# A change to a kernel

A Trainium2 kernel in raw Bass. Each change is traced through the code before it is run; then its result is given, and at the end why.

## The inputs

From the reference program:

~~~python
kernel_name = 'mk_conv_preact_d2_conv_nchw1024_r2_9e8e17'
~~~

The reference program's inputs, by name, type and shape:

~~~text
x: float32 [16, 512, 32, 32]
L0_conv_W: float32 [8, 64, 576]
L0_conv_b: float32 [8, 64]
L1_conv_conv1_w: float32 [128, 512]
L1_conv_conv1_b: float32 [128]
L1_conv_bn1_g: float32 [128]
L1_conv_bn1_b: float32 [128]
L1_conv_bn1_m: float32 [128]
L1_conv_bn1_v: float32 [128]
L1_conv_off_w: float32 [18, 128, 3, 3]
L1_conv_off_b: float32 [18]
L1_conv_dconv_w: float32 [128, 128, 3, 3]
L1_conv_dconv_b: float32 [128]
L1_conv_bn2_g: float32 [128]
L1_conv_bn2_b: float32 [128]
L1_conv_bn2_m: float32 [128]
L1_conv_bn2_v: float32 [128]
L1_conv_conv2_w: float32 [512, 128]
L1_conv_conv2_b: float32 [512]
L1_conv_bn3_g: float32 [512]
L1_conv_bn3_b: float32 [512]
L1_conv_bn3_m: float32 [512]
L1_conv_bn3_v: float32 [512]
~~~

## The kernel

This version passes the check below. Parts that the changes do not touch are left out, as marked.

~~~python
import concourse.bass as bass
from concourse import mybir
from contextlib import ExitStack
def build_program(nc, x, w_group, b_group, w_in, w_off, b_off, w_def, w_out, bn, eye, fold, blocks, offset_fold,
                  grid, tables, out):
    f32, f16, i32, u32 = mybir.dt.float32, mybir.dt.float16, mybir.dt.int32, mybir.dt.uint32
    ALU = mybir.AluOpType
    ACT = mybir.ActivationFunctionType
    IMAGES, CHANNELS, HEIGHT, WIDTH = 16, 512, 32, 32
    PIX = HEIGHT * WIDTH
    HALF = PIX // 2
    HROWS = HEIGHT // 2
    QUADS = CHANNELS // 128
    GROUPS = 8
    GIN = CHANNELS // GROUPS
    TAPS = 9
    PITCH = WIDTH + 2
    PLANE = PITCH * (HEIGHT + 2)
    TILES = 9
    ROWS = TILES * 128
    HPLANE = PITCH * (HEIGHT + 3)
    NDX = ROWS + PITCH
    CH = 128
    OFFS = 2 * TAPS
    CHUNKS = 2 * TAPS
    SHIFT = 2
    RING = 3
    TBUFS = 3
    PER = 4
    ROW = 4 * CH
    COLS = PIX // GIN
    EPS = 1e-5
    ctx = ExitStack()
    with ctx:
        def sb(name, shape, dt):
            return ctx.enter_context(nc.sbuf_tensor("sb_" + name, shape, dt))
        def sem(name):
            return ctx.enter_context(nc.semaphore(name))
# ... lines 39 to 67 left out
        bn_s = sb("bn_s", [128, 6], f32)
        bn_t = sb("bn_t", [128, 6], f32)
# ... lines 70 to 74 left out
        gs2 = sb("gs2", [128, QUADS, 6], f32)
        h_bias = sb("h_bias", [128, 1], f32)
# ... lines 77 to 86 left out
        banks = [ctx.enter_context(nc.psum_tensor(f"bank{n}", [128, 512], f32)) for n in range(8)]
# ... lines 88 to 92 left out
        shift_ps = small_ps[:, 32:33]
# ... lines 94 to 110 left out
        var1_done = sem("var1_done")
        root1_done = sem("root1_done")
        scale1_done = sem("scale1_done")
        norm1_done = sem("norm1_done")
        low1_done = sem("low1_done")
        stats2_done = sem("stats2_done")
        agg2_chain = sem("agg2_chain")
        mean2_done = sem("mean2_done")
        read2_done = sem("read2_done")
        chain2 = sem("chain2")
        var2_done = sem("var2_done")
        root2_done = sem("root2_done")
        scale2_done = sem("scale2_done")
        w1_done = sem("w1_done")
        shift_done = sem("shift_done")
        bias_done = sem("bias_done")
        conv_done = sem("conv_done")
        conv_out = sem("conv_out")
        shuf_done = sem("shuf_done")
# ... lines 130 to 138 left out
        off_done = sem("off_done")
        off_out = sem("off_out")
        offT_done = sem("offT_done")
# ... lines 142 to 155 left out
        N_CONSTS = 14
        def count(per, image, n):
            total = image * per + n
            return max(total, 0) if isinstance(image, int) else total
        def run(eng, step):
            for t in (-2, -1, 0, 1):
                step(t, t % 2, t >= 1, t >= 0, t >= -1, True)
            with eng.Fori(1, IMAGES // 2 - 1) as j:
                for u in (0, 1):
                    step(2 * j + u, u, True, True, True, True)
            step(IMAGES - 2, 0, True, True, True, False)
            step(IMAGES - 1, 1, True, True, False, False)
            step(IMAGES, 0, True, False, False, False)
        UNITS = [
            [("c", 0, 0), ("c", 0, 1)], [("c", 1, 0), ("c", 1, 1)], [("s", 0, 0), ("c", 2, 0)],
            [("s", 0, 1), ("c", 2, 1)], [("c", 3, 0), ("c", 3, 1)], [("s", 1, 0), ("c", 4, 0)],
            [("s", 1, 1), ("c", 4, 1)], [("c", 5, 0), ("c", 5, 1)], [("s", 2, 0), ("c", 6, 0)],
            [("s", 2, 1), ("c", 6, 1)], [("c", 7, 0), ("c", 7, 1)], [("s", 3, 0)], [("s", 3, 1)],
        ] + [[]] * 5
        IN_CONV = {11: (0, 1), 12: (2,), 13: (3,)}
        TABLE_SLOTS = {14: range(0, 2), 15: range(2, 5), 16: range(5, 8), 17: range(8, 9)}
        SUM_SLOTS = (2, 3, 4, 5)
        APPLY_SLOTS = (8, 9, 10, 12)
        def plane(ap, row, col, nrows):
            v = ap[:, row * PITCH:(row + nrows) * PITCH]
            return v.rearrange("p (r c) -> p r c", c=PITCH)[:, :, col:col + WIDTH]
        block = ctx.enter_context(nc.Block())
        @block.sync
        def _(sp):
            sp.wait_ge(zeroed, 1)
            for dst, src in ((raw_wg[0:64, :], w_group), (raw_wg[64:128, :], w_group), (bias0[0:64, :], b_group),
                             (w1[:, :], w_in), (raw_wo, w_off), (bias_off[0:OFFS, :], b_off), (wd[:, :], w_def),
                             (w2[:, :], w_out), (bn_sb[:, :, :], bn), (eye_sb[:, :], eye), (fold_sb[:, :], fold),
                             (blocks_sb[:, :], blocks), (ofold_sb[:, :], offset_fold), (grid_sb[:, :], grid)):
                sp.dma_start(dst, src).then_inc(consts_in, 16)
            def step(t, u, tail, b, a2, a1):
                last, nxt, new = t - 1, t + 1, t + 2
                def store(image, half, q):
                    sp.wait_ge(sum_done, count(2 * QUADS, image, half * QUADS + q + 1))
                    dst = out[bass.ds(image, 1), q].rearrange("a p n -> (a p) n")
                    sp.dma_start(dst[:, half * HALF:(half + 1) * HALF], res[:, q, :]).then_inc(stored[q], 16)
                if a1:
                    sp.wait_ge(mid_done, count(2 * QUADS, t, 2 * QUADS))
                    for q in range(QUADS):
                        sp.dma_start(x_in[:, u, q, :], x[bass.ds(new, 1), q].rearrange("a p n -> (a p) n"))\
                          .then_inc(x_loaded[u][q], 16)
                for q in range(QUADS if tail else 0):
                    store(last, 1, q)
                for s in range(CHUNKS):
                    for m in TABLE_SLOTS.get(s, ()) if a2 else ():
                        sp.wait_ge(tile_out, count(TILES, nxt, m + 1))
                        sp.dma_start(tables[(u + 1) % 2][m * 128:(m + 1) * 128, :], table_sb[:, m % TBUFS, :])\
                          .then_inc(tile_stored[m % TBUFS], 16)
                    if b and 0 <= s - SHIFT - 2 - TAPS + 1 < QUADS:
                        store(t, 0, s - SHIFT - 2 - TAPS + 1)
            run(sp, step)
            for q in range(QUADS):
                sp.wait_ge(stored[q], 16 * IMAGES * 2)
        @block.gpsimd
        def _(pool):
            def step(t, u, tail, b, a2, a1):
                if not b:
                    return
                pool.wait_ge(pos_done, count(1, t, 1))
                for n in range(TBUFS):
                    pool.wait_ge(tile_stored[n], count(16 * TILES // TBUFS, t, 16 * TILES // TBUFS))
                for c in range(CHUNKS):
                    half, k = divmod(c, TAPS)
                    pool.wait_ge(val_done, count(CHUNKS, t, c - RING + 1))
                    pool.sem_inc(pool_passed, 1)
                    for i in range(PER):
                        pool.indirect_dma_start(
                            out=rows[:, (c % RING) * PER + i, :], out_offset=None, in_=tables[u],
                            in_offset=bass.IndirectOffsetOnAxis(
                                ap=ridx[:, u, half * PER + i, k:k + 1].bitcast(u32), axis=0),
                        ).then_inc(gathered[c % RING], 16)
            run(pool, step)
        @block.scalar
        def _(act):
# ... lines 235 to 244 left out
            def step(t, u, tail, b, a2, a1):
                last, nxt, new = t - 1, t + 1, t + 2
                pn = (u + 1) % 2
                def chunk_at(s, lag):
                    v = s - SHIFT - lag
                    if v >= 0:
                        return (t, v) if b else (None, None)
                    return (last, v + CHUNKS) if tail and v + CHUNKS >= 0 else (None, None)
                def value_out(image, c):
                    act.wait_ge(valT_done, count(CHUNKS, image, c + 1))
                    act.wait_ge(def_done, count(CHUNKS, image, c - 1))
                    nc.scalar.activation(valT[:, c % 2, :], valT_ps[c % 2][:, :], ACT.Copy).then_inc(val_out, 1)
                def deform_out(image, half):
                    act.wait_ge(def_done, count(CHUNKS, image, TAPS * (half + 1)))
                    act.wait_ge(out_done, count(2 * QUADS, image, half * QUADS))
                    nc.scalar.activation(mid[:, :], def_ps[:, :], ACT.Identity, bias=bn_t[:, 1:2],
                                         scale=bn_s[:, 1:2]).then_inc(d_out, 1)
                def relu_out(image, half, q):
                    act.wait_ge(out_done, count(2 * QUADS, image, half * QUADS + q + 1))
                    act.wait_ge(stored[q], count(32, image, 16 * half))
                    nc.scalar.activation(res[:, q, :], out_ps[:, :], ACT.Relu, bias=bn_t[:, 2 + q:3 + q],
                                         scale=bn_s[:, 2 + q:3 + q]).then_inc(relu_done, 1)
                def conv_to_sbuf(g, half):
                    act.wait_ge(conv_done, count(2 * GROUPS, nxt, 2 * g + half + 1))
                    act.wait_ge(shuf_done, count(2 * QUADS, nxt, 2 * ((g - 3) // 2) + 2 if g >= 3 else 0))
                    if g == 2:
                        act.wait_ge(offT_done, count(1, nxt, 0))
                    nc.scalar.activation(conv_sb[:, g % 3, half * HALF:(half + 1) * HALF], pair_ps[half][:, :],
                                         ACT.Identity, bias=bias0[:, g:g + 1]).then_inc(conv_out, 1)
                def sums1_of(q):
                    act.wait_ge(x_loaded[u][q], (new - u) * 8 + 16)
                    if q == 0:
                        act.wait_ge(low1_done, count(2 * QUADS, new, 0))
                        act.wait_ge(mean1_done, count(1, new, 0))
                    for n, func in enumerate((ACT.Identity, ACT.Square)):
                        act.wait_ge(sums_done, count(2 * QUADS, new, 2 * q + n))
                        nc.scalar.activation(norm1[:, :], x_in[:, u, q, :], func,
                                             accum_out=sums1[:, n, q:q + 1]).then_inc(sums_done, 1)
                def apply1(q):
                    act.wait_ge(scale1_done, count(1, new, 1))
                    act.wait_ge(low1_done, count(2 * QUADS, new, 2 * q))
                    nc.scalar.activation(norm1[:, :], x_in[:, u, q, :], ACT.Identity, bias=gs1[:, 4, q:q + 1],
                                         scale=gs1[:, 3, q:q + 1]).then_inc(norm1_done, 1)
                    act.wait_ge(conv_done, count(2 * GROUPS, nxt, 4 * q + 4))
                    for e in (0, 1):
                        p = slice(64 * e, 64 * e + 64)
                        nc.scalar.activation(
                            plane(split1[p, 2 * q + e, :], 1, 1, HEIGHT),
                            x_in[p, u, q, :].rearrange("p (r c) -> p r c", c=WIDTH), ACT.Identity,
                            bias=gs1[p, 4, q:q + 1], scale=gs1[p, 3, q:q + 1]).then_inc(norm1_done, 1)
                def root2(q):
                    act.wait_ge(var2_done, count(QUADS, nxt, q + 1))
                    nc.scalar.activation(gs2[:, q, 2:3], gs2[:, q, 1:2], ACT.Sqrt, bias=eps_sb[:, 0:1])\
                      .then_inc(root2_done, 1)
                def scale_w1(q):
                    act.wait_ge(scale2_done, count(QUADS, nxt, q + 1))
                    act.wait_ge(in_done, count(2, nxt, 0))
                    w = slice(q * CH, (q + 1) * CH)
                    nc.scalar.activation(w1_norm[:, w], w1[:, w], ACT.Identity, scale=gs2[:, q, 3:4])\
                      .then_inc(w1_done, 1)
                def h_out():
                    act.wait_ge(bias_done, count(1, nxt, 1))
                    act.wait_ge(tile_done, count(TILES, nxt, 0))
                    act.wait_ge(h_low, count(1, nxt, 0))
                    act.wait_ge(diff_done, count(3, nxt, 0))
                    for half in (0, 1):
                        act.wait_ge(in_done, count(2, nxt, half + 1))
                        nc.scalar.activation(
                            plane(h_sb[:, :], 1 + half * HROWS, 1, HROWS),
                            pair_ps[half][:, :].rearrange("p (r c) -> p r c", c=WIDTH), ACT.Relu,
                            bias=h_bias[:, 0:1], scale=bn_s[:, 0:1]).then_inc(h_done, 1)
                    act.wait_ge(h_done, count(2, nxt, 2))
                    act.wait_ge(off_done, count(2, nxt, 0))
                    nc.scalar.activation(h_split[:, 0, :], h_sb[:, :], ACT.Copy).then_inc(h_high, 1)
                def tile_to_sbuf(m):
                    act.wait_ge(tile_done, count(TILES, nxt, m + 1))
                    act.wait_ge(tile_stored[m % TBUFS], count(16 * TILES // TBUFS, nxt, 16 * (m // TBUFS)))
                    nc.scalar.activation(table_sb[:, m % TBUFS, :], shuf_ps[:, :], ACT.Copy).then_inc(tile_out, 1)
                def offsets_out(half):
                    act.wait_ge(off_done, count(2, nxt, half + 1))
                    act.wait_ge(offT_done, count(1, nxt, 0))
                    nc.scalar.activation(offs_sb[:, half * HALF:(half + 1) * HALF], pair_ps[half][0:2 * OFFS, :],
                                         ACT.Identity, bias=bias_off[0:2 * OFFS, 0:1]).then_inc(off_out, 1)
                for s in range(CHUNKS):
                    image, c = chunk_at(s, 2)
                    if image is not None and c % TAPS == TAPS - 1:
                        deform_out(image, c // TAPS)
                    convs = [unit for unit in UNITS[s] if unit[0] == "c"] if a2 else []
                    if convs:
                        conv_to_sbuf(*convs[0][1:])
                    if a2 and s in (5, 8, 11, 13):
                        root2((5, 8, 11, 13).index(s))
                    if a2 and s in (6, 9, 12, 14):
                        if s < 13:
                            scale_w1((6, 9, 12).index(s))
                    if a1 and s == 7:
                        act.wait_ge(var1_done, count(1, new, 1))
                        nc.scalar.activation(gs1[:, 2, :], gs1[:, 1, :], ACT.Sqrt, bias=eps_sb[:, 0:1])\
                          .then_inc(root1_done, 1)
                    image, c = chunk_at(s, 0)
                    if image is not None:
                        value_out(image, c)
                    if a2 and s == 13:
                        scale_w1(3)
                    if a2 and s == 14:
                        h_out()
                    for m in TABLE_SLOTS.get(s, ()) if a2 else ():
                        tile_to_sbuf(m)
                        if m == 4:
                            offsets_out(0)
                    if a1 and s in SUM_SLOTS:
                        sums1_of(SUM_SLOTS.index(s))
                    if a1 and s in APPLY_SLOTS:
                        apply1(APPLY_SLOTS.index(s))
                    for unit in convs[1:]:
                        conv_to_sbuf(*unit[1:])
                    for q in range(QUADS):
                        image, c = chunk_at(s, 2 + q)
                        if image is not None and c % TAPS == TAPS - 1:
                            relu_out(image, c // TAPS, q)
                    if a2 and s == CHUNKS - 1:
                        offsets_out(1)
            run(act, step)
        @block.vector
        def _(dve):
            nc.vector.memset(bias0[:, :], 0.0)
            nc.vector.memset(bias_off[:, :], 0.0).then_inc(zeroed, 1)
            nc.vector.memset(split1[:, :, :].rearrange("p a b -> p (a b)").bitcast(f32), 0.0)
            nc.vector.memset(h_sb[:, :], 0.0)
            nc.vector.memset(eps_sb[:, :], EPS).then_inc(zeroed, 1)
            dve.wait_ge(bn_sqrt, 1)
            nc.vector.reciprocal(bn_t[:, :], bn_tmp[:, :]).then_inc(bn_chain, 1)
            dve.wait_ge(bn_chain, 1)
            nc.vector.tensor_tensor(bn_s[:, :], bn_t[:, :], bn_sb[:, :, 0], ALU.mult)
            nc.vector.tensor_tensor(bn_tmp[:, :], bn_sb[:, :, 4], bn_sb[:, :, 2], ALU.subtract).then_inc(bn_chain, 1)
            dve.wait_ge(bn_chain, 2)
            nc.vector.tensor_tensor(bn_t[:, :], bn_tmp[:, :], bn_s[:, :], ALU.mult).then_inc(bn_chain, 1)
            dve.wait_ge(bn_chain, 3)
            nc.vector.tensor_tensor(bn_t[:, :], bn_t[:, :], bn_sb[:, :, 1], ALU.add).then_inc(bn_chain, 1)
            dve.wait_ge(w_high, 1)
            for g in range(GROUPS):
# ... lines 386 to 389 left out
            def step(t, u, tail, b, a2, a1):
                last, nxt, new = t - 1, t + 1, t + 2
                pn = (u + 1) % 2
                def chunk_at(s, lag):
                    v = s - SHIFT - lag
                    if v >= 0:
                        return (t, u, v) if b else (None, None, None)
                    return (last, pn, v + CHUNKS) if tail and v + CHUNKS >= 0 else (None, None, None)
                def interpolate(image, parity, c):
                    half, k = divmod(c, TAPS)
                    first = (c % RING) * PER
                    dve.wait_ge(gathered[c % RING],
                                count(16 * PER * CHUNKS // RING, image, 16 * PER * (c // RING + 1)))
                    for i in range(PER):
                        r = rows[:, first + i, :]
                        op = nc.vector.scalar_tensor_tensor(
                            r[:, 0:2 * CH], r[:, 2 * CH:4 * CH], frac[:, parity, half * PER + i, k, 0:1],
                            r[:, 0:2 * CH], ALU.mult, ALU.add)
                    op.then_inc(lerp_y, 1)
                    dve.wait_ge(valT_done, count(CHUNKS, image, c - 1))
                    dve.wait_ge(lerp_y, count(CHUNKS, image, c + 1))
                    for i in range(PER):
                        r = rows[:, first + i, :]
                        op = nc.vector.scalar_tensor_tensor(
                            val[:, c % 2, i * CH:(i + 1) * CH], r[:, CH:2 * CH],
                            frac[:, parity, half * PER + i, k, 1:2], r[:, 0:CH], ALU.mult, ALU.add)
                    op.then_inc(val_done, 1)
                def add_residual(image, parity, half, q):
                    dve.wait_ge(relu_done, count(2 * QUADS, image, half * QUADS + q + 1))
                    nc.vector.tensor_tensor(res[:, q, :], res[:, q, :],
                                            x_mid[:, parity, q, half * HALF:(half + 1) * HALF], ALU.add)\
                      .then_inc(sum_done, 1)
                def variance1():
                    dve.wait_ge(mean1_done, count(1, new, 1))
                    nc.vector.tensor_scalar(gs1[:, 0:2, :].rearrange("p a b -> p (a b)"), stat1_ps, 1.0 / PIX, None,
                                            ALU.mult).then_inc(read1_done, 1)
                    dve.wait_ge(read1_done, count(1, new, 1))
                    nc.vector.tensor_tensor(gs1[:, 5, :], gs1[:, 0, :], gs1[:, 0, :], ALU.mult).then_inc(chain1, 1)
                    dve.wait_ge(chain1, count(2, new, 1))
                    nc.vector.tensor_tensor(gs1[:, 1, :], gs1[:, 1, :], gs1[:, 5, :], ALU.subtract)\
                      .then_inc(var1_done, 1)
                def scale1():
                    dve.wait_ge(root1_done, count(1, new, 1))
                    nc.vector.reciprocal(gs1[:, 3, :], gs1[:, 2, :]).then_inc(chain1, 1)
                    dve.wait_ge(chain1, count(2, new, 2))
                    nc.vector.scalar_tensor_tensor(gs1[:, 4, :], gs1[:, 0, :], -1.0, gs1[:, 3, :], ALU.mult,
                                                   ALU.mult).then_inc(scale1_done, 1)
                def low1(q):
                    for e in (0, 1):
                        p, o = slice(64 * e, 64 * e + 64), slice(64 - 64 * e, 128 - 64 * e)
                        dve.wait_ge(norm1_done, count(3 * QUADS, new, 3 * q + e + 2))
                        nc.vector.tensor_tensor(
                            plane(split1[o, 2 * q + e, :], 1, 1, HEIGHT),
                            norm1[p, :].rearrange("p (r c) -> p r c", c=WIDTH),
                            plane(split1[p, 2 * q + e, :], 1, 1, HEIGHT), ALU.subtract).then_inc(low1_done, 1)
                def add_shuffled(q, half):
                    dve.wait_ge(shuf_done, count(2 * QUADS, nxt, 2 * q + half + 1))
                    dve.wait_ge(sum_done, count(2 * QUADS, last, half * QUADS + q + 1))
                    h = slice(half * HALF, (half + 1) * HALF)
                    nc.vector.tensor_tensor(x_mid[:, pn, q, h], shuf_ps[:, :], x_in[:, pn, q, h], ALU.add)\
                      .then_inc(mid_done, 1)
                def statistics2(q):
                    dve.wait_ge(mid_done, count(2 * QUADS, nxt, 2 * q + 2))
                    for a in (0, 1):
                        op = nc.vector.bn_stats(raw2[:, a, :], x_mid[:, pn, q, a * HALF:(a + 1) * HALF])
                    op.then_inc(agg2_chain, 1)
                    dve.wait_ge(agg2_chain, count(2 * QUADS, nxt, 2 * q + 1))
                    dve.sem_inc(dve_passed, 1)
                    nc.vector.bn_aggr(mv2[:, q, :], raw2[:, :, :]).then_inc(agg2_chain, 1)
                    dve.wait_ge(agg2_chain, count(2 * QUADS, nxt, 2 * q + 2))
                    nc.vector.scalar_tensor_tensor(mv2[:, q, 1:2], mv2[:, q, 0:1], mv2[:, q, 0:1], mv2[:, q, 1:2],
                                                   ALU.mult, ALU.add).then_inc(stats2_done, 1)
                def variance2(q):
                    dve.wait_ge(mean2_done, count(QUADS, nxt, q + 1))
                    nc.vector.tensor_copy(gs2[:, q, 0:2], stat2_ps[:, 2 * q:2 * q + 2]).then_inc(read2_done, 1)
                    dve.wait_ge(read2_done, count(QUADS, nxt, q + 1))
                    nc.vector.tensor_tensor(gs2[:, q, 5:6], gs2[:, q, 0:1], gs2[:, q, 0:1], ALU.mult)\
                      .then_inc(chain2, 1)
                    dve.wait_ge(chain2, count(2 * QUADS, nxt, 2 * q + 1))
                    nc.vector.tensor_tensor(gs2[:, q, 1:2], gs2[:, q, 1:2], gs2[:, q, 5:6], ALU.subtract)\
                      .then_inc(var2_done, 1)
                def scale2(q):
                    dve.wait_ge(root2_done, count(QUADS, nxt, q + 1))
                    nc.vector.reciprocal(gs2[:, q, 3:4], gs2[:, q, 2:3]).then_inc(chain2, 1)
                    dve.wait_ge(chain2, count(2 * QUADS, nxt, 2 * q + 2))
                    nc.vector.scalar_tensor_tensor(gs2[:, q, 4:5], gs2[:, q, 0:1], -1.0, gs2[:, q, 3:4], ALU.mult,
                                                   ALU.mult).then_inc(scale2_done, 1)
                def differences():
                    dve.wait_ge(h_high, count(1, nxt, 1))
                    nc.vector.tensor_tensor(h_split[:, 1, :], h_sb[:, :], h_split[:, 0, :], ALU.subtract)\
                      .then_inc(h_low, 1)
                    dve.wait_ge(tile_done, count(TILES, nxt, 0))
                    nc.vector.tensor_tensor(dx, h_sb[:, 1:NDX + 1], h_sb[:, 0:NDX], ALU.subtract)\
                      .then_inc(diff_done, 1)
                    nc.vector.tensor_tensor(dy, h_sb[:, PITCH:PITCH + ROWS], h_sb[:, 0:ROWS], ALU.subtract)\
                      .then_inc(diff_done, 1)
                    dve.wait_ge(diff_done, count(3, nxt, 1))
                    nc.vector.tensor_tensor(dxy, dx[:, PITCH:PITCH + ROWS], dx[:, 0:ROWS], ALU.subtract)\
                      .then_inc(diff_done, 1)
                def coordinates():
                    dve.wait_ge(offT_done, count(1, t, 1))
                    nc.vector.tensor_tensor(pos[:, :], offT_ps[:, :], grid_sb[:, :], ALU.add).then_inc(pos_chain, 1)
                    dve.wait_ge(pos_chain, count(8, t, 1))
                    nc.vector.tensor_scalar(pos[:, :], pos[:, :], -1.0, float(HEIGHT), ALU.max, ALU.min)\
                      .then_inc(pos_chain, 1)
                    dve.wait_ge(pos_chain, count(8, t, 2))
                    nc.vector.tensor_copy(posi[:, :], pos[:, :]).then_inc(pos_chain, 1)
                    dve.wait_ge(pos_chain, count(8, t, 3))
                    nc.vector.tensor_copy(posf[:, :], posi[:, :]).then_inc(pos_chain, 1)
                    dve.wait_ge(pos_chain, count(8, t, 4))
                    nc.vector.tensor_tensor(posg[:, :], posf[:, :], pos[:, :], ALU.is_gt).then_inc(pos_chain, 1)
                    dve.wait_ge(pos_chain, count(8, t, 5))
                    nc.vector.tensor_tensor(posf[:, :], posf[:, :], posg[:, :], ALU.subtract).then_inc(pos_chain, 1)
                    dve.wait_ge(pos_chain, count(8, t, 6))
                    nc.vector.tensor_scalar(posf[:, :], posf[:, :], float(HEIGHT - 1), None, ALU.min)\
                      .then_inc(pos_chain, 1)
                    dve.wait_ge(pos_chain, count(8, t, 7))
                    yx = posf[:, :].rearrange("p (a b c) -> p a b c", b=TAPS, c=2)
                    row = posg[:, 0:8 * TAPS].rearrange("p (a b) -> p a b", b=TAPS)
                    nc.vector.scalar_tensor_tensor(row, yx[:, :, :, 0], float(PITCH), yx[:, :, :, 1], ALU.mult,
                                                   ALU.add).then_inc(pos_chain, 1)
                    dve.wait_ge(pos_chain, count(8, t, 8))
                    nc.vector.tensor_scalar(ridx[:, u, :, :], row, float(PITCH + 1), None, ALU.add)
                    nc.vector.tensor_tensor(frac[:, u, :, :, :].rearrange("p a b c -> p (a b c)"), pos[:, :],
                                            posf[:, :], ALU.subtract).then_inc(pos_done, 1)
                for s in range(CHUNKS):
                    image, parity, c = chunk_at(s, 0)
                    if image is not None:
                        interpolate(image, parity, c)
                    if b and s == 0:
                        coordinates()
                    if a2 and s == 14:
                        differences()
                    if a2 and s in (5, 8, 11):
                        variance2((5, 8, 11).index(s))
                    if a2 and s in (6, 9, 12, 13):
                        scale2((6, 9, 12, 13).index(s))
                    if a2 and s == 13:
                        dve.wait_ge(shift_done, count(1, nxt, 1))
                        nc.vector.tensor_scalar(h_bias[:, :], shift_ps, bn_s[:, 0:1], bn_t[:, 0:1], ALU.mult, ALU.add)\
                          .then_inc(bias_done, 1)
                    if a1 and s == 7:
                        variance1()
                    if a1 and s == 8:
                        scale1()
                    if a1 and s - 1 in APPLY_SLOTS:
                        low1(APPLY_SLOTS.index(s - 1))
                    for q in range(QUADS):
                        image, parity, c = chunk_at(s, 2 + q)
                        if image is not None and c % TAPS == TAPS - 1:
                            add_residual(image, parity, c // TAPS, q)
                    for unit in UNITS[s] if a2 else []:
                        if unit[0] == "s":
                            add_shuffled(*unit[1:])
                            if unit[2] == 1:
                                statistics2(unit[1])
                    if a2 and s == 12:
                        variance2(3)
            run(dve, step)
        @block.tensor
        def _(pe):
            pe.wait_ge(w_low, 1)
            def step(t, u, tail, b, a2, a1):
                last, nxt, new = t - 1, t + 1, t + 2
                pn = (u + 1) % 2
                def chunk_at(s, lag):
                    v = s - SHIFT - lag
                    if v >= 0:
                        return (t, v) if b else (None, None)
                    return (last, v + CHUNKS) if tail and v + CHUNKS >= 0 else (None, None)
                def transpose_values(image, c):
                    pe.wait_ge(val_done, count(CHUNKS, image, c + 1))
                    pe.wait_ge(val_out, count(CHUNKS, image, c - 1))
                    for i in range(PER):
                        op = nc.tensor.transpose(valT_ps[c % 2][:, i * CH:(i + 1) * CH],
                                                 val[:, c % 2, i * CH:(i + 1) * CH], eye_sb[:, :])
                    op.then_inc(valT_done, 1)
                def deform(image, c):
                    half, k = divmod(c, TAPS)
                    pe.wait_ge(val_out, count(CHUNKS, image, c + 1))
                    if k == 0:
                        pe.wait_ge(d_out, count(2, image, half))
                    nc.tensor.matmul(def_ps[:, :], wd[:, k * CH:(k + 1) * CH], valT[:, c % 2, :], start=k == 0,
                                     stop=k == TAPS - 1).then_inc(def_done, 1)
                def out_conv(image, half, q):
                    if q == 0:
                        pe.wait_ge(d_out, count(2, image, half + 1))
                    pe.wait_ge(relu_done, count(2 * QUADS, image, half * QUADS + q))
                    nc.tensor.matmul(out_ps[:, :], w2[:, q * 128:(q + 1) * 128], mid[:, :], start=True, stop=True)\
                      .then_inc(out_done, 1)
                def mean1():
                    pe.wait_ge(sums_done, count(2 * QUADS, new, 2 * QUADS))
                    if a2:
                        pe.wait_ge(read2_done, count(QUADS, nxt, 1))
                    nc.tensor.matmul(stat1_ps, blocks_sb[:, :], sums1[:, :, :].rearrange("p a b -> p (a b)"),
                                     start=True, stop=True).then_inc(mean1_done, 1)
                def mean2(q):
                    pe.wait_ge(stats2_done, count(QUADS, nxt, q + 1))
                    if q == 0:
                        pe.wait_ge(pos_done, count(1, nxt, 0))
                    elif q == 1 and a1:
                        pe.wait_ge(read1_done, count(1, new, 1))
                    else:
                        pe.wait_ge(read2_done, count(QUADS, nxt, q))
                    nc.tensor.matmul(stat2_ps[:, 2 * q:2 * q + 2], blocks_sb[:, :], mv2[:, q, :], start=True,
                                     stop=True).then_inc(mean2_done, 1)
                def group_conv(g, half):
                    pe.wait_ge(low1_done, count(2 * QUADS, nxt, g + 1))
                    n = 2 * g + half
                    if n >= 2:
                        pe.wait_ge(conv_out, count(2 * GROUPS, nxt, n - 1))
                    else:
                        pe.wait_ge(off_out, count(2, nxt, 0))
                    for k in range(TAPS):
                        ky, kx = divmod(k, 3)
                        op = nc.tensor.matmul(pair_ps[half][:, :], wg[:, g, k, :],
                                              plane(split1[:, g, :], ky + half * HROWS, kx, HROWS),
                                              start=k == 0, stop=k == TAPS - 1)
                    op.then_inc(conv_done, 1)
                def shuffle(q, half):
                    pe.wait_ge(conv_out, count(2 * GROUPS, nxt, 4 * q + 4))
                    if q == half == 0:
                        pe.wait_ge(tile_out, count(TILES, nxt, 0))
                    else:
                        pe.wait_ge(mid_done, count(2 * QUADS, nxt, 2 * q + half))
                    for e in (0, 1):
                        for jj in range(COLS // 2):
# ... lines 617 to 621 left out
                    op.then_inc(shuf_done, 1)
                def in_conv(q):
                    pe.wait_ge(w1_done, count(QUADS, nxt, q + 1))
                    for half in (0, 1):
                        if q == 0:
                            pe.wait_ge(conv_out, count(2 * GROUPS, nxt, 2 * GROUPS - 1 + half))
                        op = nc.tensor.matmul(pair_ps[half][:, :], w1_norm[:, q * CH:(q + 1) * CH],
                                              x_mid[:, pn, q, half * HALF:(half + 1) * HALF], start=q == 0,
                                              stop=q == QUADS - 1)
                        if q == QUADS - 1:
                            op.then_inc(in_done, 1)
                def shift_product():
                    pe.wait_ge(scale2_done, count(QUADS, nxt, QUADS))
                    for q in range(QUADS):
                        op = nc.tensor.matmul(shift_ps, w1[:, q * CH:(q + 1) * CH], gs2[:, q, 4:5], start=q == 0,
                                              stop=q == QUADS - 1)
                    op.then_inc(shift_done, 1)
                def table_tile(m):
                    pe.wait_ge(tile_out, count(TILES, nxt, m))
                    if m == 0:
                        pe.wait_ge(mid_done, count(2 * QUADS, nxt, 2 * QUADS))
                        pe.wait_ge(diff_done, count(3, nxt, 3))
                    r = slice(m * 128, (m + 1) * 128)
                    for i, src in enumerate((h_sb[:, r], dx[:, r], dy[:, r], dxy[:, r])):
                        op = nc.tensor.transpose(shuf_ps[:, i * CH:(i + 1) * CH], src, eye_sb[:, :])
                    op.then_inc(tile_done, 1)
                def offset_conv(m):
                    for n in range(4 * m, 4 * m + 4):
                        half, r = divmod(n, 2 * TAPS)
                        k, part = divmod(r, 2)
                        ky, kx = divmod(k, 3)
                        if n == 0:
                            pe.wait_ge(h_high, count(1, nxt, 1))
                            pe.wait_ge(h_low, count(1, nxt, 1))
                        op = nc.tensor.matmul(pair_ps[half][0:2 * OFFS, :], wo[:, k, :],
                                              plane(h_split[:, part, :], ky + half * HROWS, kx, HROWS),
                                              start=r == 0, stop=r == 2 * TAPS - 1)
                        if r == 2 * TAPS - 1:
                            op.then_inc(off_done, 1)
                def transpose_offsets():
                    pe.wait_ge(off_out, count(2, t, 2))
                    for i in range(8):
                        op = nc.tensor.matmul(offT_ps[:, i * OFFS:(i + 1) * OFFS], offs_sb[:, i * 128:(i + 1) * 128],
                                              ofold_sb[:, :], start=True, stop=True)
                    op.then_inc(offT_done, 1)
                for s in range(CHUNKS):
                    if b and s == 0:
                        transpose_offsets()
                    units = UNITS[s] if a2 else []
                    for unit in units[:1]:
                        (group_conv if unit[0] == "c" else shuffle)(*unit[1:])
                    if a2 and s == 13:
                        shift_product()
                    early = 1 if s > 14 else 0
                    if a2 and s in TABLE_SLOTS and early:
                        m = TABLE_SLOTS[s][0]
                        offset_conv(m)
                        table_tile(m)
                    image, c = chunk_at(s, 0)
                    if image is not None:
                        transpose_values(image, c)
                    if a2 and s in (4, 7, 10):
                        mean2(s // 3 - 1)
                    if a1 and s == 6:
                        mean1()
                    for q in range(QUADS):
                        image, c = chunk_at(s, 2 + q)
                        if image is not None and c % TAPS == TAPS - 1:
                            out_conv(image, c // TAPS, q)
                    for unit in units[1:]:
                        (group_conv if unit[0] == "c" else shuffle)(*unit[1:])
                    if a2:
                        for q in IN_CONV.get(s, ()):
                            in_conv(q)
                    if a2 and s == 12:
                        mean2(3)
                    if a2 and s in TABLE_SLOTS:
                        for m in TABLE_SLOTS[s][early:]:
                            offset_conv(m)
                            table_tile(m)
                    image, c = chunk_at(s, 1)
                    if image is not None:
                        deform(image, c)
            run(pe, step)
def constants():
    import numpy as np
    eye = np.eye(128, dtype=np.float32)
    fold = np.concatenate([np.eye(64, dtype=np.float32)] * 2)
    blocks = np.kron(np.eye(8, dtype=np.float32), np.full((16, 16), 1 / 16, np.float32))
# ... lines 711 to 718 left out
def kernel(x, L0_conv_W, L0_conv_b, L1_conv_conv1_w, L1_conv_conv1_b, L1_conv_bn1_g, L1_conv_bn1_b, L1_conv_bn1_m,
# ... lines 720 to 725 left out
    def wide(*vectors):
        return np.stack([np.asarray(v).reshape(-1, 128).T for v in vectors], axis=-1)
# ... lines 728 to 745 left out
    args = [nc.dram_tensor(name, a.shape, mybir.dt.from_np(a.dtype), kind="ExternalInput").ap()
            for name, a in arrays.items()]
    tables = [nc.dram_tensor(f"table{n}", (9 * 128, 512), mybir.dt.float32, kind="Internal").ap() for n in (0, 1)]
    out = nc.dram_tensor("out", (16, 4, 128, 1024), mybir.dt.float32, kind="ExternalOutput").ap()
# ... lines 750 to 753 left out
~~~

## The check

Each version is built for the chip and then run in the instruction-level simulator with its race detector on. The run must end, and the outputs must be finite and agree with the reference within bounds. A version can fail by a data race, a semaphore race, a deadlock, NaN or inf, wrong values, a read of memory that it has not written, or a refusal by the build. The simulator fills memory that was never written with NaN and refuses most reads of bytes that still belong to an earlier tile.

## Change 1, to the kernel above

~~~diff
--- before.py
+++ after.py
@@ -117,7 +117,8 @@
         agg2_chain = sem("agg2_chain")
         mean2_done = sem("mean2_done")
         read2_done = sem("read2_done")
-        chain2 = sem("chain2")
+        square2 = sem("square2")
+        recip2 = sem("recip2")
         var2_done = sem("var2_done")
         root2_done = sem("root2_done")
         scale2_done = sem("scale2_done")
@@ -167,13 +168,15 @@
             step(IMAGES - 1, 1, True, True, False, False)
             step(IMAGES, 0, True, False, False, False)
         UNITS = [
-            [("c", 0, 0), ("c", 0, 1)], [("c", 1, 0), ("c", 1, 1)], [("s", 0, 0), ("c", 2, 0)],
-            [("s", 0, 1), ("c", 2, 1)], [("c", 3, 0), ("c", 3, 1)], [("s", 1, 0), ("c", 4, 0)],
-            [("s", 1, 1), ("c", 4, 1)], [("c", 5, 0), ("c", 5, 1)], [("s", 2, 0), ("c", 6, 0)],
-            [("s", 2, 1), ("c", 6, 1)], [("c", 7, 0), ("c", 7, 1)], [("s", 3, 0)], [("s", 3, 1)],
+            [("c", 0, 0), ("c", 0, 1)], [("c", 1, 0), ("c", 1, 1)], [("c", 2, 0), ("s", 0, 0)],
+            [("c", 2, 1), ("c", 3, 0)], [("s", 0, 1), ("c", 3, 1)], [("c", 4, 0), ("s", 1, 0)],
+            [("c", 4, 1), ("s", 1, 1)], [("c", 5, 0), ("c", 5, 1)], [("c", 6, 0), ("s", 2, 0)],
+            [("c", 6, 1), ("s", 2, 1)], [("c", 7, 0), ("c", 7, 1)], [("s", 3, 0)], [("s", 3, 1)],
         ] + [[]] * 5
-        IN_CONV = {11: (0, 1), 12: (2,), 13: (3,)}
-        TABLE_SLOTS = {14: range(0, 2), 15: range(2, 5), 16: range(5, 8), 17: range(8, 9)}
+        MEAN2, VAR2, ROOT2, SCALE2, W1 = (5, 7, 10, 12), (6, 8, 11, 12), (7, 9, 11, 13), (8, 10, 12, 13), (9, 11, 12, 13)
+        IN_CONV = {11: (0,), 12: (1,), 13: (2, 3)}
+        DIFF_SLOT = 14
+        TABLE_SLOTS = {15: range(0, 3), 16: range(3, 6), 17: range(6, 9)}
         SUM_SLOTS = (2, 3, 4, 5)
         APPLY_SLOTS = (8, 9, 10, 12)
         def plane(ap, row, col, nrows):
@@ -206,8 +209,8 @@
                         sp.wait_ge(tile_out, count(TILES, nxt, m + 1))
                         sp.dma_start(tables[(u + 1) % 2][m * 128:(m + 1) * 128, :], table_sb[:, m % TBUFS, :])\
                           .then_inc(tile_stored[m % TBUFS], 16)
-                    if b and 0 <= s - SHIFT - 2 - TAPS + 1 < QUADS:
-                        store(t, 0, s - SHIFT - 2 - TAPS + 1)
+                    if b and 0 <= s - SHIFT - 3 - TAPS + 1 < QUADS:
+                        store(t, 0, s - SHIFT - 3 - TAPS + 1)
             run(sp, step)
             for q in range(QUADS):
                 sp.wait_ge(stored[q], 16 * IMAGES * 2)
@@ -320,23 +323,27 @@
                     act.wait_ge(tile_done, count(TILES, nxt, m + 1))
                     act.wait_ge(tile_stored[m % TBUFS], count(16 * TILES // TBUFS, nxt, 16 * (m // TBUFS)))
                     nc.scalar.activation(table_sb[:, m % TBUFS, :], shuf_ps[:, :], ACT.Copy).then_inc(tile_out, 1)
-                def offsets_out(half):
-                    act.wait_ge(off_done, count(2, nxt, half + 1))
-                    act.wait_ge(offT_done, count(1, nxt, 0))
+                def offsets_out(image, half):
+                    act.wait_ge(off_done, count(2, image, half + 1))
+                    act.wait_ge(offT_done, count(1, image, 0))
                     nc.scalar.activation(offs_sb[:, half * HALF:(half + 1) * HALF], pair_ps[half][0:2 * OFFS, :],
                                          ACT.Identity, bias=bias_off[0:2 * OFFS, 0:1]).then_inc(off_out, 1)
                 for s in range(CHUNKS):
                     image, c = chunk_at(s, 2)
                     if image is not None and c % TAPS == TAPS - 1:
                         deform_out(image, c // TAPS)
-                    convs = [unit for unit in UNITS[s] if unit[0] == "c"] if a2 else []
-                    if convs:
-                        conv_to_sbuf(*convs[0][1:])
-                    if a2 and s in (5, 8, 11, 13):
-                        root2((5, 8, 11, 13).index(s))
-                    if a2 and s in (6, 9, 12, 14):
-                        if s < 13:
-                            scale_w1((6, 9, 12).index(s))
+                    late = [unit for unit in UNITS[s - 1][1:] if unit[0] == "c"] if a2 and s else []
+                    for unit in late:
+                        conv_to_sbuf(*unit[1:])
+                    for unit in UNITS[s][:1] if a2 else []:
+                        if unit[0] == "c":
+                            conv_to_sbuf(*unit[1:])
+                    if b and s == 0:
+                        offsets_out(t, 1)
+                    if a2 and s in ROOT2:
+                        root2(ROOT2.index(s))
+                    if a2 and s in W1:
+                        scale_w1(W1.index(s))
                     if a1 and s == 7:
                         act.wait_ge(var1_done, count(1, new, 1))
                         nc.scalar.activation(gs1[:, 2, :], gs1[:, 1, :], ACT.Sqrt, bias=eps_sb[:, 0:1])\
@@ -344,26 +351,20 @@
                     image, c = chunk_at(s, 0)
                     if image is not None:
                         value_out(image, c)
-                    if a2 and s == 13:
-                        scale_w1(3)
-                    if a2 and s == 14:
+                    if a2 and s == DIFF_SLOT:
                         h_out()
                     for m in TABLE_SLOTS.get(s, ()) if a2 else ():
                         tile_to_sbuf(m)
-                        if m == 4:
-                            offsets_out(0)
+                        if m == 5:
+                            offsets_out(nxt, 0)
                     if a1 and s in SUM_SLOTS:
                         sums1_of(SUM_SLOTS.index(s))
                     if a1 and s in APPLY_SLOTS:
                         apply1(APPLY_SLOTS.index(s))
-                    for unit in convs[1:]:
-                        conv_to_sbuf(*unit[1:])
                     for q in range(QUADS):
                         image, c = chunk_at(s, 2 + q)
                         if image is not None and c % TAPS == TAPS - 1:
                             relu_out(image, c // TAPS, q)
-                    if a2 and s == CHUNKS - 1:
-                        offsets_out(1)
             run(act, step)
         @block.vector
         def _(dve):
@@ -464,14 +465,14 @@
                     nc.vector.tensor_copy(gs2[:, q, 0:2], stat2_ps[:, 2 * q:2 * q + 2]).then_inc(read2_done, 1)
                     dve.wait_ge(read2_done, count(QUADS, nxt, q + 1))
                     nc.vector.tensor_tensor(gs2[:, q, 5:6], gs2[:, q, 0:1], gs2[:, q, 0:1], ALU.mult)\
-                      .then_inc(chain2, 1)
-                    dve.wait_ge(chain2, count(2 * QUADS, nxt, 2 * q + 1))
+                      .then_inc(square2, 1)
+                    dve.wait_ge(square2, count(QUADS, nxt, q + 1))
                     nc.vector.tensor_tensor(gs2[:, q, 1:2], gs2[:, q, 1:2], gs2[:, q, 5:6], ALU.subtract)\
                       .then_inc(var2_done, 1)
                 def scale2(q):
                     dve.wait_ge(root2_done, count(QUADS, nxt, q + 1))
-                    nc.vector.reciprocal(gs2[:, q, 3:4], gs2[:, q, 2:3]).then_inc(chain2, 1)
-                    dve.wait_ge(chain2, count(2 * QUADS, nxt, 2 * q + 2))
+                    nc.vector.reciprocal(gs2[:, q, 3:4], gs2[:, q, 2:3]).then_inc(recip2, 1)
+                    dve.wait_ge(recip2, count(QUADS, nxt, q + 1))
                     nc.vector.scalar_tensor_tensor(gs2[:, q, 4:5], gs2[:, q, 0:1], -1.0, gs2[:, q, 3:4], ALU.mult,
                                                    ALU.mult).then_inc(scale2_done, 1)
                 def differences():
@@ -516,18 +517,10 @@
                     image, parity, c = chunk_at(s, 0)
                     if image is not None:
                         interpolate(image, parity, c)
-                    if b and s == 0:
-                        coordinates()
-                    if a2 and s == 14:
-                        differences()
-                    if a2 and s in (5, 8, 11):
-                        variance2((5, 8, 11).index(s))
-                    if a2 and s in (6, 9, 12, 13):
-                        scale2((6, 9, 12, 13).index(s))
-                    if a2 and s == 13:
-                        dve.wait_ge(shift_done, count(1, nxt, 1))
-                        nc.vector.tensor_scalar(h_bias[:, :], shift_ps, bn_s[:, 0:1], bn_t[:, 0:1], ALU.mult, ALU.add)\
-                          .then_inc(bias_done, 1)
+                    if a2 and s in VAR2[:3]:
+                        variance2(VAR2.index(s))
+                    if a2 and s in SCALE2:
+                        scale2(SCALE2.index(s))
                     if a1 and s == 7:
                         variance1()
                     if a1 and s == 8:
@@ -535,7 +528,7 @@
                     if a1 and s - 1 in APPLY_SLOTS:
                         low1(APPLY_SLOTS.index(s - 1))
                     for q in range(QUADS):
-                        image, parity, c = chunk_at(s, 2 + q)
+                        image, parity, c = chunk_at(s, 3 + q)
                         if image is not None and c % TAPS == TAPS - 1:
                             add_residual(image, parity, c // TAPS, q)
                     for unit in UNITS[s] if a2 else []:
@@ -543,8 +536,16 @@
                             add_shuffled(*unit[1:])
                             if unit[2] == 1:
                                 statistics2(unit[1])
-                    if a2 and s == 12:
+                    if b and s == 0:
+                        coordinates()
+                    if a2 and s == VAR2[3]:
                         variance2(3)
+                    if a2 and s == SCALE2[3]:
+                        dve.wait_ge(shift_done, count(1, nxt, 1))
+                        nc.vector.tensor_scalar(h_bias[:, :], shift_ps, bn_s[:, 0:1], bn_t[:, 0:1], ALU.mult, ALU.add)\
+                          .then_inc(bias_done, 1)
+                    if a2 and s == DIFF_SLOT:
+                        differences()
             run(dve, step)
         @block.tensor
         def _(pe):
@@ -599,7 +600,7 @@
                     if n >= 2:
                         pe.wait_ge(conv_out, count(2 * GROUPS, nxt, n - 1))
                     else:
-                        pe.wait_ge(off_out, count(2, nxt, 0))
+                        pe.wait_ge(off_out, count(2, nxt, half - 1))
                     for k in range(TAPS):
                         ky, kx = divmod(k, 3)
                         op = nc.tensor.matmul(pair_ps[half][:, :], wg[:, g, k, :],
@@ -665,23 +666,21 @@
                                               ofold_sb[:, :], start=True, stop=True)
                     op.then_inc(offT_done, 1)
                 for s in range(CHUNKS):
-                    if b and s == 0:
-                        transpose_offsets()
                     units = UNITS[s] if a2 else []
                     for unit in units[:1]:
                         (group_conv if unit[0] == "c" else shuffle)(*unit[1:])
+                    if b and s == 0:
+                        transpose_offsets()
                     if a2 and s == 13:
                         shift_product()
-                    early = 1 if s > 14 else 0
-                    if a2 and s in TABLE_SLOTS and early:
-                        m = TABLE_SLOTS[s][0]
-                        offset_conv(m)
-                        table_tile(m)
+                    if a2 and s in TABLE_SLOTS:
+                        offset_conv(TABLE_SLOTS[s][0])
+                        table_tile(TABLE_SLOTS[s][0])
                     image, c = chunk_at(s, 0)
                     if image is not None:
                         transpose_values(image, c)
-                    if a2 and s in (4, 7, 10):
-                        mean2(s // 3 - 1)
+                    if a2 and s in MEAN2[:3]:
+                        mean2(MEAN2.index(s))
                     if a1 and s == 6:
                         mean1()
                     for q in range(QUADS):
@@ -690,15 +689,13 @@
                             out_conv(image, c // TAPS, q)
                     for unit in units[1:]:
                         (group_conv if unit[0] == "c" else shuffle)(*unit[1:])
-                    if a2:
-                        for q in IN_CONV.get(s, ()):
-                            in_conv(q)
-                    if a2 and s == 12:
+                    for q in IN_CONV.get(s, ()) if a2 else ():
+                        in_conv(q)
+                    if a2 and s == MEAN2[3]:
                         mean2(3)
-                    if a2 and s in TABLE_SLOTS:
-                        for m in TABLE_SLOTS[s][early:]:
-                            offset_conv(m)
-                            table_tile(m)
+                    for m in TABLE_SLOTS.get(s, ())[1:] if a2 else ():
+                        offset_conv(m)
+                        table_tile(m)
                     image, c = chunk_at(s, 1)
                     if image is not None:
                         deform(image, c)
~~~

### Trace

1. Diff, in order.
 - `chain2` becomes `square2` and `recip2`.
 - `UNITS` is reordered. New slot tables are `MEAN2`, `VAR2`, `ROOT2`, `SCALE2`, `W1`, `IN_CONV`, `DIFF_SLOT` and `TABLE_SLOTS` (15 to 17).
 - SP: half-0 stores go one slot later.
 - ACT: `offsets_out(image, half)`; half 0 follows tile 5, half 1 moves to slot 0 of the next step. A second conv unit is drained in the next slot, before the first unit.
 - DVE: `variance2` and `scale2` are re-slotted, bias and differences go to the end of their slots 13 and 14, coordinates go to the end of slot 0, and `add_residual` gets lag 3.
 - PE: `group_conv` waits `off_out` at `half - 1`; `transpose_offsets` follows the first unit; table tiles, means and `in_conv` are re-slotted.

2. Semaphore split. At DVE slot 8, variance2(1) now runs before scale2(0), so shared counts 2q+1 and 2q+2 would be met out of turn. With the split, `square2` reaches 4·nxt+q+1 only from square q, and `recip2` likewise. The orders 6,8,11,12 and 8,10,12,13 are monotone. One net semaphore is added; the total is left out, and 256 exist.

3. Conv order. PE reads slots as c00 c01 | c10 c11 | c20 s00 | c21 c30 | s01 c31 | c40 s10 | c41 s11 | c50 c51 | c60 s20 | c61 s21 | c70 c71 | s30 | s31. ACT drains c00 | c01 c10 | c11 c20 | c21 | c30 | c31 c40 | c41 | c50 | c51 c60 | c61 | c70 | c71. Both follow n = 0..15, so `conv_done` and `conv_out` counts name the right unit.

4. Is there a cycle through `conv_out` at n-1?
 - c11 (PE slot 1, end) needs 2 = c01, ACT slot 1 start, whose conv ended PE slot 0.
 - s00 needs 4 = c11, ACT slot 2 start.
 - c30 (n=6) needs 5 = c20, ACT slot 2.
 - c31 needs 6 = c21, ACT slot 3.
 - s10 needs 8 = c31, ACT slot 5.
 - s20 needs 12 = c51, ACT slot 8 start.
 - s30 needs 16 = c71, ACT slot 11 start.
 None waits on something later on its own queue.

5. `conv_sb` reuse. g=3 at ACT slot 4 waits `shuf_done` 2, given by s01, PE's first unit in slot 4; s01 needs `mid_done` 1 from DVE slot 2. g=5 at ACT slot 7 waits 4 from s11, PE slot 6. g=7 at slot 10 waits 6 from s21, PE slot 9. Slots g%3 are free each time.

6. Residual against x_mid. Half 1 of `last` now runs at s=4+q. add_shuffled(0,1) moved to slot 4 and waits `sum_done` 5 for last. The add_residual loop for q=0 comes before the units loop in slot 4, after relu at ACT slot 3. s11 in slot 6 needs q=1, done in slot 5. s21 in slot 9 needs slot 6; s31 needs slot 7. No self-wait. Half 0 adds run at 13..16 and stores at SP 13..16. A relu overwriting `res` still waits `stored[q]`.

7. Statistics chain, with the small bank.
 - DVE slot 4 statistics2(0), PE 5 mean2(0), DVE 6 variance2(0), PE 6 mean1 (waits `read2_done` 1), DVE 7 variance1, PE 7 mean2(1) (waits `read1_done`; stats from DVE 6), DVE 8 variance2(1).
 - PE 10 mean2(2) needs `read2_done` 2 (DVE 8) and stats from DVE 9; DVE 11 variance2(2).
 - PE 12 mean2(3) waits DVE 12's units, and variance2(3) follows them.
 Every PE write to the bank waits for the previous DVE read, so no collision appears. mean2(0) waits `pos_done`, which covers the moved coordinates. With a1 false, mean2(1) waits `read2_done` 1, also fine.

8. Root, scale and weights. ACT 7 root2(0); DVE 8 scale2(0); ACT 9 root2(1) then scale_w1(0); DVE 10 scale2(1). ACT 11 root2(2) waits DVE 11 variance2(2), which sits just after interpolate(c=9); that needs `valT_done` 8, PE slot 9. ACT 12 scale_w1(2) waits DVE 12 scale2(2), before the units. ACT 13 root2(3) needs the end of DVE 12; DVE 13 scale2(3) follows, then ACT 13 scale_w1(3). PE 13 shift_product needs only scale2(3), and DVE's bias wait is at the end of slot 13. Does interpolate at DVE 13 (c=11) need PE 13? It needs `valT_done` 10, chunk 9, PE slot 11. Closed.

9. in_conv. q=0 at PE 11 needs w1 1 (ACT 9) and `conv_out` 15, 16 (ACT 10, 11). q=1 at 12 needs ACT 11. q=2,3 at 13 need ACT 12 and ACT 13, before value_out there. x_mid[q] is ordered through w1, scale2 and stats. Nothing else writes pair_ps between the start at q=0 and the stop at q=3, so the Trainium skill's warning about a second group's clear in one bank does not bite.

10. h and tables. ACT 14 h_out waits bias and `in_done`, both from slot 13. DVE 14 differences follow `h_high`. PE 15 offset_conv(0) waits h_high/h_low, tile 0 waits diff 3. ACT 15 value_out(c=13) needs the PE 15 transpose, placed after tile 0; tiles 1 and 2 come after it and meet ACT's tile loop. PE 16 tile 3 needs `tile_out` 3, ACT 15. ACT 16 value_out(c=14) needs `def_done` 13, deform(12), PE 15 end. ACT tile 3 needs SP's store 0 (SP 15); tile 6 needs store 3 (SP 16). SP's residual stores ahead of them need DVE 13 to 15. All nine tiles are covered.

11. Offsets. n=17 closes half 0 inside offset_conv(4), PE 16, so `offsets_out(nxt, 0)` after tile 5 is met. n=35 is in offset_conv(8), PE 17. Half 1 is drained at ACT slot 0 of the next step, guarded by b, which equals the previous a2 (-1..14 becomes 0..15), so none is dropped.

12. Does group_conv overwrite undrained offsets? c00 waits `off_out` 2(t+1)-1 = 2t+1: half 0 of image t drained, pair_ps[0] free. c01 waits 2t+2: half 1 drained. ACT slot 0 does conv_to_sbuf(0,0) first, which needs c00 only, then half 1. PE's transpose_offsets waits 2t+2 after c00 was issued. At t=-1 the count clamps to 0. No cycle, no overwrite.

13. offs_sb placement is left out; the g==2 `offT_done` wait hints that it may share conv_sb slot 2. Under that reading c20 at slot 2 still waits `offT_done` t+1, and half 0 at slot 16 follows `shuf_done` 6 seen by ACT. The transpose's write of offT_ps follows the bias read through the `diff_done` wait at PE 15.

14. Coordinates at the end of DVE 0 need PE slot 0's transpose only; its first consumer is chunk 0 at slot 2, parity u. split1: apply1 at 8, 9, 10, 12 waits conv_done 4, 8, 12, 16, met at PE 3, 4, 7, 10. Final step t=16 runs only tail work, with residuals at 4..7.

15. Weighing: no fault found. The riskiest new access is group_conv(0,0) into pair_ps[0] before half 1 is drained; `pe.wait_ge(off_out, count(2, nxt, half - 1))` closes it. Remaining doubt lies in the left-out aliases. A pass is forecast.

Verdict before the run: it passes the check (chance of passing: 88 in 100).

### Result

The version passed the check.

## Why change 1 passed

A near version deadlocked:

~~~text
DeadlockException: Deadlock detected!
simulate(): machine quiescent with 45 timeline(s) still parked — deadlock:
  core 0 I-2263: parked on SemWait { wait: SyncWait { sync_type: semaphore, id: 122, ant_name: Some("scale1_done"), wait_mode: sem_ge_imm, wait_value: Some(2), wait_reg: None }, receive_overhead_ns: 4 }
  core 0 I-4071: parked on SemWait { wait: SyncWait { sync_type: semaphore, id: 129, ant_name: Some("chain2"), wait_mode: sem_ge_imm, wait_value: Some(3), wait_reg: None }, receive_overhead_ns: 7 }
[cut]
~~~

From that version to this one:

~~~diff
--- before.py
+++ after.py
@@ -118,5 +118,6 @@
         mean2_done = sem("mean2_done")
         read2_done = sem("read2_done")
-        chain2 = sem("chain2")
+        square2 = sem("square2")
+        recip2 = sem("recip2")
         var2_done = sem("var2_done")
         root2_done = sem("root2_done")
@@ -465,12 +466,12 @@
                     dve.wait_ge(read2_done, count(QUADS, nxt, q + 1))
                     nc.vector.tensor_tensor(gs2[:, q, 5:6], gs2[:, q, 0:1], gs2[:, q, 0:1], ALU.mult)\
-                      .then_inc(chain2, 1)
-                    dve.wait_ge(chain2, count(2 * QUADS, nxt, 2 * q + 1))
+                      .then_inc(square2, 1)
+                    dve.wait_ge(square2, count(QUADS, nxt, q + 1))
                     nc.vector.tensor_tensor(gs2[:, q, 1:2], gs2[:, q, 1:2], gs2[:, q, 5:6], ALU.subtract)\
                       .then_inc(var2_done, 1)
                 def scale2(q):
                     dve.wait_ge(root2_done, count(QUADS, nxt, q + 1))
-                    nc.vector.reciprocal(gs2[:, q, 3:4], gs2[:, q, 2:3]).then_inc(chain2, 1)
-                    dve.wait_ge(chain2, count(2 * QUADS, nxt, 2 * q + 2))
+                    nc.vector.reciprocal(gs2[:, q, 3:4], gs2[:, q, 2:3]).then_inc(recip2, 1)
+                    dve.wait_ge(recip2, count(QUADS, nxt, q + 1))
                     nc.vector.scalar_tensor_tensor(gs2[:, q, 4:5], gs2[:, q, 0:1], -1.0, gs2[:, q, 3:4], ALU.mult,
                                                    ALU.mult).then_inc(scale2_done, 1)
~~~

The easiest break is in the DVE's own order. At slot 8, `variance2(1)` now runs before `scale2(0)`. With `square2` and `recip2` separate, `dve.wait_ge(square2, count(QUADS, nxt, q + 1))` counts only squares. For the first image, q=1 waits for 2, which its own square supplies after that of q=0. `recip2` likewise rises once per q, so neither wait depends on the order between the two functions.

The near version kept one `chain2`, with targets `2 * q + 1` and `2 * q + 2`, which assume the order variance, scale, variance, scale. In slot 6 `variance2(0)` brings it to 1, and in slot 8 `variance2(1)` brings it to 2 and then waits for 3. The missing increment is the reciprocal of `scale2(0)`, issued later on the same queue. This is the message's `chain2`, `wait_value: Some(3)`.

The `scale1_done` wait for 2 is most likely ACT's `apply1(0)` in slot 8, with new = 1: `scale1()` stands behind the stuck wait on the DVE. The old tables (variance in slots 5, 8, 11, 12; scale in 6, 9, 12, 13) kept the alternation, and that protected the shared counter. The rule comes from the code and is confirmed by the message.

The trace in hindsight. The forecast was right. Step 2 decided it: it names slot 8, the swapped order and the split that allows it. Step 14 is false in one number: "waits conv_done 4, 8, 12, 16, met at PE 3, 4, 7, 10". The value 4 is reached by c11, the second unit of PE slot 1, so the list is 1, 4, 7, 10; the conclusion stands. Step 13 rests on left-out placements of `offs_sb` and `offT_ps`, and calls the first a hint. The pass shows no fault from those aliases under the simulator and its race detector, and clears the early `group_conv` wait of step 12 there; behaviour on a chip is not run.

To carry over. When a change re-slots two functions of one engine that share a cumulative semaphore, list the increments in the new issue order and check that each wait's target is reached by increments issued before it.
